# A change to a kernel

A Trainium2 kernel in raw Bass. Each change is traced through the code before it is run; then its result is given, and at the end why.

## The inputs

From the reference program:

~~~python
kernel_name = 'mk_lm_tower_d1_tok_ids512_r4_8582a1'
~~~

The reference program's inputs, by name, type and shape:

~~~text
x: int32 [8, 256]
L0_tok_weight: float32 [8000, 128]
L0_attn_Wx: float32 [512, 128]
L0_attn_bx: float32 [512]
L0_attn_Wfx: float32 [512, 128]
L0_attn_bfx: float32 [512]
L0_attn_Wslice: float32 [32, 64]
L0_attn_bslice: float32 [32]
L0_attn_Wq: float32 [64, 64]
L0_attn_Wk: float32 [64, 64]
L0_attn_Wv: float32 [64, 64]
L0_attn_Wout: float32 [128, 512]
L0_attn_bout: float32 [128]
L0_attn_temperature: float32 [1, 8, 1, 1]
L0_ffn_Wq: float32 [512, 128]
L0_ffn_bq: float32 [512]
L0_ffn_ln_g: float32 [64]
L0_ffn_ln_b: float32 [64]
L0_ffn_keys0: float32 [64, 32]
L0_ffn_keys1: float32 [64, 32]
L0_ffn_expert_down: float32 [4096, 128]
L0_ffn_expert_up: float32 [4096, 128]
~~~

## The kernel

This version passes the check below. Parts that the changes do not touch are left out, as marked.

~~~python
import concourse.bass as bass
import concourse.mybir as mybir
from contextlib import ExitStack
def tower_program(nc, ids, tok, wx, wfxT, wsT, bxT, bfx, bslice, attn_wq, attn_wk, attn_wv, woutT, bout,
                  temperature, ffn_wqT, bq, ln_g, ln_b, keys0, keys1, downT, up, out):
    F32, I32 = mybir.dt.float32, mybir.dt.int32
    ALU, ACT, AX = mybir.AluOpType, mybir.ActivationFunctionType, mybir.AxisListType.X
    ds = bass.ds
    P = 128
    TILES = ids.shape[1]
    D = tok.shape[1]
    TPB = 2
    BATCHES = TILES // TPB
    H = temperature.shape[1]
    DH = wsT.shape[0]
    M = wsT.shape[1]
    HM = H * M
    CH = HM // P
    HPC = H // CH
    INNER = H * DH
    PK = keys0.shape[0]
    HALF = keys0.shape[1]
    K = 16
    HS = 2 * H
    E = 2 * PK
    LO = 16
    HI = E // LO
    EPS = 1e-5
    IDX = 7
    UNIT = float(2 ** 23) * 1000 / 1024
    ONE = float(2 ** 23)
    TOP = 2 ** 31 - 2 ** 24
    LEAST = 2.0 ** -126
    RECTS = [(0, 1, 0, 16), (1, 16, 0, 1), (1, 2, 1, 8), (2, 8, 1, 2), (2, 5, 2, 5)]
    NC = sum((a1 - a0) * (b1 - b0) for a0, a1, b0, b1 in RECTS)
    GRP = 4
    NG = P // GRP // 4
    ctx = ExitStack()
    with ctx:
        def sb(name, shape, dt=F32):
            return ctx.enter_context(nc.sbuf_tensor(name, shape, dt))
        def ps(name, shape=(P, 512)):
            return ctx.enter_context(nc.psum_tensor(name, list(shape), F32))
        def sem(name):
            return ctx.enter_context(nc.semaphore(name))
        ident = sb("ident", [P, P])
        ones = sb("ones", [1, P])
        idx_iota = sb("idx_iota", [P, PK], I32)
        lo_iota = sb("lo_iota", [P, LO])
        hi_iota = sb("hi_iota", [P, HI])
        eps_c = sb("eps_c", [P, HS])
        mhalf_c = sb("mhalf_c", [P, HS])
        top_c = sb("top_c", [P, H], I32)
        one_bias = sb("one_bias", [P, 1])
        exp_bias = sb("exp_bias", [P, 1])
        spare = sb("spare", [P, 2])
        ids_sb = sb("ids_sb", [P, TILES], I32)
        wx_sb = sb("wx_sb", [DH, H, D])
        wfxT_sb = sb("wfxT_sb", [D, INNER])
        wsT_sb = sb("wsT_sb", [DH, M])
        bxT_sb = sb("bxT_sb", [DH, H])
        bfx_sb = sb("bfx_sb", [1, INNER])
        bsl_sb = sb("bsl_sb", [1, M])
        aq_sb = sb("aq_sb", [DH, DH])
        ak_sb = sb("ak_sb", [DH, DH])
        av_sb = sb("av_sb", [DH, DH])
        wout_sb = sb("wout_sb", [DH, H, D])
        bout_sb = sb("bout_sb", [1, D])
        temp_sb = sb("temp_sb", [P, H])
        rtemp = sb("rtemp", [P, H])
        lw = sb("lw", [D, HM])
        lb = sb("lb", [1, HM])
        mqk = sb("mqk", [DH, DH])
        vw = sb("vw", [DH, H, D])
        wqT_sb = sb("wqT_sb", [D, H, DH])
        bq_sb = sb("bq_sb", [1, H, DH])
        g_sb = sb("g_sb", [P, DH])
        b_sb = sb("b_sb", [P, DH])
        wmean = sb("wmean", [P, 2, H])
        wqc = sb("wqc", [D, H, DH])
        bqc = sb("bqc", [1, H, DH])
        wqg = sb("wqg", [D, H, DH])
        bqg = sb("bqg", [1, H, DH])
        k_raw = sb("k_raw", [PK, 2, HALF])
        k_sq = sb("k_sq", [PK, 2, HALF])
        k_ss = sb("k_ss", [PK, 2])
        k_rn = sb("k_rn", [PK, 2])
        k_unit = sb("k_unit", [PK, 2, 2, HALF])
        kb = sb("kb", [P, 4, PK])
        downT_sb = sb("downT_sb", [D, E])
        up_sb = sb("up_sb", [E, D])
        h_all = sb("h_all", [P, TILES, D])
        gate = sb("gate", [P, TILES, E])
        a_st = sb("a_st", [P, TPB, 6])
        a_mv = sb("a_mv", [P, TPB, 2])
        a_rs = sb("a_rs", [P, TPB])
        a_x = sb("a_x", [P, TPB, D + 1])
        a_xT = sb("a_xT", [P, TPB, P])
        a_mx = sb("a_mx", [P, TPB * H])
        a_e = sb("a_e", [P, TPB * H, M])
        a_sum = sb("a_sum", [P, TPB * H])
        a_rsum = sb("a_rsum", [P, TPB * H])
        a_sw = sb("a_sw", [P, TPB, HM])
        a_swT = sb("a_swT", [P, CH, TPB * P])
        a_den = sb("a_den", [P, CH])
        a_rden = sb("a_rden", [P, CH])
        a_sn = sb("a_sn", [P, CH, D + 1])
        a_snT = sb("a_snT", [P, HM])
        a_nnT = sb("a_nnT", [1, HM])
        a_stT = sb("a_stT", [DH, HM])
        a_uT = sb("a_uT", [DH, HM])
        a_sv = sb("a_sv", [P, CH, D])
        a_smx = sb("a_smx", [P, CH])
# ... lines 114 to 134 left out
        q_n = sb("q_n", [P, HS, HALF])
        q_nT = sb("q_nT", [P, 4, P])
        y = [sb(f"y{k}", [P, HS * PK], I32) for k in range(2)]
        key = sb("key", [P, HS, PK])
        keym = sb("keym", [P, HS, PK])
        best = [sb(f"best{k}", [P, HS, K]) for k in range(2)]
        base = [sb(f"base{k}", [P, HS], I32) for k in range(2)]
        based = sb("based", [P, H], I32)
        rel = sb("rel", [P, HS, K], I32)
        cand = sb("cand", [P, H, NC], I32)
        candc = sb("candc", [P, H, NC])
        candm = sb("candm", [P, H, NC])
        win = sb("win", [P, H, K])
        valb = sb("valb", [P, H * K], I32)
        hlb = sb("hlb", [P, 2, H * K], I32)
        wexp = [sb(f"wexp{k}", [P, H, K]) for k in range(2)]
        hl = [sb(f"hl{k}", [P, 2, H * K]) for k in range(2)]
# ... lines 152 to 164 left out
        pM = ps("pM")
        pQ = ps("pQ")
        pS = ps("pS", [P, 1024])
        pT = ps("pT")
        loaded = sem("loaded"); ids_in = sem("ids_in"); gathered0 = sem("gathered0"); gathered = sem("gathered")
        pc = sem("pc"); setup_v = sem("setup_v"); setup_p = sem("setup_p"); setup_t = sem("setup_t")
        setup_a = sem("setup_a")
        A = {n: sem("a_" + n + "_done") for n in (
            "st", "mv", "t", "rs", "x", "xTp", "xT", "lg", "mx", "sub", "exp", "sum", "rsum", "sw", "s", "swTp", "swT",
            "den", "rden", "sn", "snTp", "snT", "stp", "stT", "up", "uT", "scp", "smx", "ssub", "sexp", "ssum",
            "srs", "at", "atT", "pp", "p", "op", "h2")}
        F = {n: sem("f_" + n + "_done") for n in (
            "st", "mv", "t", "rs", "x2", "x2Tp", "x2T", "q", "inner", "sq", "gate", "ss", "t1", "t2", "rq", "qr", "q1",
            "sq2", "ss2", "t3", "rn", "qn", "qnTp", "qnT", "sc", "y")}
        S = {n: sem("s_" + n + "_done") for n in (
            "key", "first", "mask", "second", "base", "based", "rel", "cand", "clamp", "wfirst", "wmask", "wsecond",
            "dec", "wexp", "hl", "wsum", "wrec", "wn", "t3p", "t3", "ohl", "ohh", "ohw", "sctp", "sct",
            "act", "actTp", "actT", "mix", "res")}
        spilled = sem("spilled")
        wacc_in = [sem(f"wacc_in{k}") for k in range(2)]
        stored = [sem(f"stored{k}") for k in range(2)]
        LOADS = [(wx_sb[:, :, :], wx.rearrange("(h d) i -> d h i", d=DH)), (wsT_sb[:, :], wsT), (bxT_sb[:, :], bxT),
                 (bsl_sb[:, :], bslice), (temp_sb[:, :], temperature.partition_broadcast(P)),
                 (aq_sb[:, :], attn_wq), (ak_sb[:, :], attn_wk), (av_sb[:, :], attn_wv),
                 (wout_sb[:, :, :], woutT.rearrange("(h i) o -> i h o", i=DH)), (wfxT_sb[:, :], wfxT),
                 (bfx_sb[:, :], bfx), (bout_sb[:, :], bout),
                 (wqT_sb[:, :, :], ffn_wqT.rearrange("p (h d) -> p h d", d=DH)),
                 (bq_sb[:, :, :], bq.rearrange("p (h d) -> p h d", d=DH)),
                 (g_sb[:, :], ln_g.partition_broadcast(P)), (b_sb[:, :], ln_b.partition_broadcast(P)),
                 (k_raw[:, 0, :], keys0), (k_raw[:, 1, :], keys1), (downT_sb[:, :], downT), (up_sb[:, :], up[0:E, :])]
        ALL_LOADED = 16 * len(LOADS)
        FIRST, LAST = -1, BATCHES + 1
        LOOP0, LOOP1 = 3, BATCHES - 1
        def by_group(row):
            return row.rearrange("p (g n) -> p n g", g=GRP).unsqueeze(2).broadcast_to([P, P // GRP, HI, GRP])
        def stages(i, k):
            if i is None:
                return True, True, True, True, True, True
            t = [2 * i + k - n for n in range(5)]
            return (i + 1 < BATCHES, *[0 <= x < TILES for x in t])
        scratch = [nc.dram_tensor(f"scratch{k}", [P, E], F32, kind="Internal").ap() for k in range(2)]
        block = ctx.enter_context(nc.Block())
        @block.sync
        def _(sp):
            sp.dma_start(ids_sb[:, :], ids).then_inc(ids_in, 16)
            for dst, src in LOADS:
                sp.dma_start(dst, src).then_inc(loaded, 16)
            def slot(i, k, on):
                _, _, _, _, sc_on, mix_on = on
                t3_, t4 = 2 * i + k - 3, 2 * i + k - 4
                if mix_on:
                    sp.wait_ge(S["res"], t4 + 1)
                    sp.dma_start(out[ds(t4 * P, P), :], res[k][:, :]).then_inc(stored[k], 16)
                if sc_on:
                    kk = 1 - k
                    sp.wait_ge(S["sct"], t3_ + 1)
                    sp.wait_ge(S["act"], max(t3_ - 1, 0) if isinstance(t3_, int) else t3_ - 1)
                    for g in range(GRP):
                        sp.dma_start(
                            scratch[kk].rearrange("(g c j) (h l) -> g (j h) c l", g=GRP, c=NG, l=LO)[g],
                            sct[g:P:GRP, :, g * LO:(g + 1) * LO]).then_inc(spilled, 16)
                    sp.wait_ge(spilled, 16 * GRP * (t3_ + 1))
                    sp.dma_start(wacc[kk][:, :], scratch[kk]).then_inc(wacc_in[kk], 16)
            for i in range(FIRST, LOOP0):
                for k in range(2):
                    slot(i, k, stages(i, k))
            with sp.Fori(LOOP0, LOOP1) as i:
                for k in range(2):
                    slot(i, k, stages(None, k))
            for i in range(LOOP1, LAST + 1):
                for k in range(2):
                    slot(i, k, stages(i, k))
            for k in range(2):
                sp.wait_ge(stored[k], 16 * (TILES // 2))
        @block.gpsimd
        def _(gp):
            G = nc.gpsimd
# ... lines 242 to 246 left out
            for t in range(TILES):
                G.indirect_dma_start(h_all[:, t, :], None, tok[:, :],
                                     bass.IndirectOffsetOnAxis(ap=ids_sb[:, t:t + 1], axis=0)).then_inc(
                                         gathered0 if t < TPB else gathered, 16)
                if t == TPB - 1:
                    G.iota(idx_iota[:, :], [[1, PK]], 0, 0)
# ... lines 253 to 257 left out
                    gp.wait_ge(pc, 3)
                    gp.wait_ge(setup_v, 1)
                    G.tensor_tensor(k_rn[:, :], k_ss[:, :], mhalf_c[0:PK, 0:2], ALU.pow).then_inc(setup_p, 1)
            def slot(i, k, on):
                att, q_on, _, pair_on, sc_on, mix_on = on
                b = i + 1
                t0, t2, t3_, t4 = 2 * i + k, 2 * i + k - 2, 2 * i + k - 3, 2 * i + k - 4
                if mix_on:
                    gp.wait_ge(wacc_in[k], 16 * (i - 1))
                    gp.wait_ge(F["gate"], i - 1)
                    gp.wait_ge(S["actTp"], t4)
                    G.tensor_tensor(act[:, :], wacc[k][:, :], gate[:, ds(t4, 1), :], ALU.mult).then_inc(S["act"], 1)
                if q_on:
                    gp.wait_ge(F["mv"], t0 + 1)
# ... lines 272 to 279 left out
                if pair_on:
# ... lines 281 to 283 left out
                    gp.wait_ge(S["base"], t2 + 1)
                    G.tensor_tensor(based[:, :], bs[:, :, 1], top_c[:, :], ALU.subtract).then_inc(S["based"], 1)
                    G.tensor_tensor(rl[:, :, 0, :], bt[:, :, 0, :],
                                    bs[:, :, 0:1].broadcast_to([P, H, K]), ALU.subtract)
                    gp.wait_ge(S["based"], t2 + 1)
                    G.tensor_tensor(rl[:, :, 1, :], bt[:, :, 1, :],
                                    based[:, :].unsqueeze(2).broadcast_to([P, H, K]), ALU.subtract
                                    ).then_inc(S["rel"], 1)
                    gp.wait_ge(S["rel"], t2 + 1)
                    gp.wait_ge(S["clamp"], t2)
                    at = 0
                    for n, (a0, a1, b0, b1) in enumerate(RECTS):
                        na, nb = a1 - a0, b1 - b0
                        o = cand[:, :, at:at + na * nb].rearrange("p h (a b) -> p h a b", b=nb)
                        ins = G.tensor_tensor(
                            o, rl[:, :, 0, a0:a1].unsqueeze(3).broadcast_to([P, H, na, nb]),
                            rl[:, :, 1, b0:b1].unsqueeze(2).broadcast_to([P, H, na, nb]), ALU.add)
                        at += na * nb
                    ins.then_inc(S["cand"], 1)
                if sc_on:
# ... lines 304 to 307 left out
                    G.tensor_tensor(wn[:, :, :], wexp[kk][:, :, :],
                                    wrec[:, :].unsqueeze(2).broadcast_to([P, H, K]), ALU.mult).then_inc(S["wn"], 1)
                if q_on:
                    gp.wait_ge(pc, 3)
                    gp.wait_ge(F["ss"], t0 + 1)
                    G.tensor_scalar(q_t[:, :], q_ss[:, :], 1.0 / DH, EPS, ALU.mult, ALU.add).then_inc(F["t1"], 1)
                    gp.wait_ge(F["t1"], t0 + 1)
                    G.tensor_tensor(q_rs[:, :], q_t[:, :], mhalf_c[:, 0:H], ALU.pow).then_inc(F["rq"], 1)
                    gp.wait_ge(F["qr"], t0 + 1)
                    G.tensor_tensor(q_1[:, :, :], q_r[:, :, :], b_sb[:, :].unsqueeze(1).broadcast_to([P, H, DH]),
                                    ALU.add).then_inc(F["q1"], 1)
                if att and k == 0:
                    gp.wait_ge(A["rsum"], b + 1)
                    G.tensor_tensor(a_sw[:, :, :].rearrange("p t (h m) -> p (t h) m", m=M), a_e[:, :, :],
                                    a_rsum[:, :].unsqueeze(2).broadcast_to([P, TPB * H, M]),
                                    ALU.mult).then_inc(A["sw"], 1)
                if sc_on:
                    gp.wait_ge(S["ohh"], t3_ + 1)
                    gp.wait_ge(S["sctp"], t3_)
                    G.tensor_tensor(ohw[:, :, :, :], ohh[:, :, :, :], by_group(t3[:, 0, :]), ALU.mult).then_inc(S["ohw"], 1)
                if q_on:
                    gp.wait_ge(F["ss2"], t0 + 1)
                    G.tensor_tensor(q_rn[:, :], q_ss2[:, :], mhalf_c[:, :], ALU.pow).then_inc(F["rn"], 1)
                    gp.wait_ge(F["rn"], t0 + 1)
                    G.tensor_tensor(q_n[:, :, :], q_1[:, :, :].rearrange("p h (s d) -> p (h s) d", d=HALF),
                                    q_rn[:, :].unsqueeze(2).broadcast_to([P, HS, HALF]),
                                    ALU.mult).then_inc(F["qn"], 1)
            for i in range(FIRST, LOOP0):
                for k in range(2):
                    slot(i, k, stages(i, k))
            with gp.Fori(LOOP0, LOOP1) as i:
                for k in range(2):
                    slot(i, k, stages(None, k))
            for i in range(LOOP1, LAST + 1):
                for k in range(2):
                    slot(i, k, stages(i, k))
        @block.vector
        def _(dv):
            V = nc.vector
            V.memset(ones[:, :], 1.0)
            V.memset(one_bias[:, :], ONE)
            V.memset(exp_bias[:, :], -float(TOP >> IDX) / UNIT)
            V.memset(kb[:, :, :], 0.0)
            for k in range(TPB):
                V.memset(a_x[:, k, D:D + 1], 1.0)
            dv.wait_ge(loaded, ALL_LOADED)
            V.tensor_tensor(k_sq[:, :, :], k_raw[:, :, :], k_raw[:, :, :], ALU.mult).then_inc(setup_t, 1)
            dv.wait_ge(setup_t, 1)
            V.tensor_reduce(k_rn[:, :], k_sq[:, :, :], AX, ALU.add).then_inc(setup_t, 1)
            dv.wait_ge(setup_t, 2)
            V.tensor_scalar(k_ss[:, :], k_rn[:, :], 1e-24, None, ALU.max).then_inc(setup_v, 1)
            V.reciprocal(rtemp[:, :], temp_sb[:, :])
            V.tensor_reduce(wmean[:, 0, :], wqT_sb[:, :, :], AX, ALU.add)
            V.tensor_reduce(wmean[0:1, 1, :], bq_sb[:, :, :], AX, ALU.add).then_inc(setup_t, 1)
            dv.wait_ge(setup_t, 3)
            V.tensor_scalar(wmean[:, 0, :], wmean[:, 0, :], 1.0 / DH, None, ALU.mult)
            V.tensor_scalar(wmean[0:1, 1, :], wmean[0:1, 1, :], 1.0 / DH, None, ALU.mult).then_inc(setup_t, 1)
            dv.wait_ge(setup_t, 4)
            V.tensor_tensor(wqc[:, :, :], wqT_sb[:, :, :], wmean[:, 0, :].unsqueeze(2).broadcast_to([D, H, DH]),
                            ALU.subtract)
            V.tensor_tensor(bqc[:, :, :], bq_sb[:, :, :], wmean[0:1, 1, :].unsqueeze(2).broadcast_to([1, H, DH]),
                            ALU.subtract).then_inc(setup_t, 1)
            dv.wait_ge(setup_t, 5)
            V.tensor_tensor(wqg[:, :, :], wqc[:, :, :], g_sb[:, :].unsqueeze(1).broadcast_to([D, H, DH]), ALU.mult)
            V.tensor_tensor(bqg[:, :, :], bqc[:, :, :], g_sb[0:1, :].unsqueeze(1).broadcast_to([1, H, DH]),
                            ALU.mult)
            dv.wait_ge(setup_p, 1)
            for s in range(2):
                for r in range(2):
                    V.tensor_scalar(k_unit[:, r, s, :], k_raw[:, s, :], k_rn[:, s:s + 1], None,
                                    ALU.mult).then_inc(setup_v, 1)
            dv.wait_ge(setup_a, 1)
            V.tensor_tensor(lw[:, :].rearrange("p (h m) -> p h m", m=M),
                            pA[:, 0:HM].rearrange("p (h m) -> p h m", m=M),
                            rtemp[:, :].unsqueeze(2).broadcast_to([D, H, M]), ALU.mult)
            V.tensor_tensor(lb[:, :].rearrange("p (h m) -> p h m", m=M),
                            pB[0:1, 0:HM].rearrange("p (h m) -> p h m", m=M),
                            rtemp[0:1, :].unsqueeze(2).broadcast_to([1, H, M]), ALU.mult)
            V.tensor_copy(mqk[:, :], pC[0:DH, 0:DH])
            for n in range(2):
                V.tensor_copy(vw[:, 4 * n:4 * n + 4, :], pS[0:DH, 512 * n:512 * n + 512].rearrange(
                    "p (h o) -> p h o", o=D))
            for n in range(4):
                last = V.tensor_copy(kb[32 * n:32 * n + 32, n, :], pQ[32 * n:32 * n + 32, 0:PK])
            last.then_inc(setup_v, 1)
            def att_stats(b):
                dv.wait_ge(gathered0, 16 * TPB)
                if not isinstance(b, int) or b > 0:
                    dv.wait_ge(gathered, 16 * (TILES - TPB))
                for k in range(TPB):
                    last = V.bn_stats(a_st[:, k, :], h_all[:, ds(b * TPB + k, 1), :])
                last.then_inc(A["st"], 1)
                dv.wait_ge(A["st"], b + 1)
                V.memset(spare[:, 0:1], 0.0)
                for k in range(TPB):
                    last = V.bn_aggr(a_mv[:, k, :], a_st[:, k, :])
                last.then_inc(A["mv"], 1)
            def att_norm(b):
                dv.wait_ge(A["rs"], b + 1)
                for k in range(TPB):
                    last = V.tensor_scalar(a_x[:, k, 0:D], h_all[:, ds(b * TPB + k, 1), :].squeeze(1), a_mv[:, k, 0:1],
                                           a_rs[:, k:k + 1], ALU.subtract, ALU.mult)
                last.then_inc(A["x"], 1)
            lg = pB[:, :].rearrange("p (g m) -> p g m", m=M)
            def att_max(b):
                dv.wait_ge(A["lg"], b + 1)
                V.tensor_reduce(a_mx[:, :], lg, AX, ALU.max).then_inc(A["mx"], 1)
            def att_sub(b):
                dv.wait_ge(A["mx"], b + 1)
                V.tensor_tensor(a_e[:, :, :], lg, a_mx[:, :].unsqueeze(2).broadcast_to([P, TPB * H, M]),
                                ALU.subtract).then_inc(A["sub"], 1)
            def att_sum(b):
                dv.wait_ge(A["exp"], b + 1)
                V.tensor_reduce(a_sum[:, :], a_e[:, :, :], AX, ALU.add).then_inc(A["sum"], 1)
            def att_rsum(b):
                dv.wait_ge(A["sum"], b + 1)
                V.reciprocal(a_rsum[:, :], a_sum[:, :]).then_inc(A["rsum"], 1)
            sl = pC[:, 0:CH * (D + 1)].rearrange("p (c d) -> p c d", d=D + 1)
            def att_token(b):
                dv.wait_ge(A["s"], b + 1)
                V.tensor_scalar(a_den[:, :], sl[:, :, D], EPS, None, ALU.add).then_inc(A["den"], 1)
                dv.wait_ge(A["den"], b + 1)
                V.reciprocal(a_rden[:, :], a_den[:, :]).then_inc(A["rden"], 1)
                dv.wait_ge(A["rden"], b + 1)
                V.tensor_tensor(a_sn[:, :, :], sl, a_rden[:, :].unsqueeze(2).broadcast_to([P, CH, D + 1]),
                                ALU.mult).then_inc(A["sn"], 1)
            scp = pA[:, 256:256 + CH * M].rearrange("p (c m) -> p c m", m=M)
            def att_smax(b):
                dv.wait_ge(A["scp"], b + 1)
                V.tensor_reduce(a_smx[:, :], scp, AX, ALU.max).then_inc(A["smx"], 1)
                dv.wait_ge(A["smx"], b + 1)
                V.tensor_tensor(a_se[:, :, :], scp, a_smx[:, :].unsqueeze(2).broadcast_to([P, CH, M]),
                                ALU.subtract).then_inc(A["ssub"], 1)
            def att_ssum(b):
                dv.wait_ge(A["sexp"], b + 1)
                V.tensor_reduce(a_ssum[:, :], a_se[:, :, :], AX, ALU.add).then_inc(A["ssum"], 1)
                dv.wait_ge(A["ssum"], b + 1)
                V.reciprocal(a_srs[:, :], a_ssum[:, :]).then_inc(A["srs"], 1)
            def att_probs(b):
                dv.wait_ge(A["srs"], b + 1)
                V.tensor_tensor(a_at[:, :, :], a_se[:, :, :], a_srs[:, :].unsqueeze(2).broadcast_to([P, CH, M]),
                                ALU.mult).then_inc(A["at"], 1)
                dv.wait_ge(A["at"], b + 1)
                V.transpose(a_atT[:, :, :].rearrange("p c m -> p (c m)"),
                            a_at[:, :, :].rearrange("p c m -> p (c m)")).then_inc(A["atT"], 1)
            def att_residual(b):
                dv.wait_ge(A["op"], b + 1)
                hb = h_all[:, ds(b * TPB, TPB), :]
                V.tensor_tensor(hb, pB[:, 0:TPB * D].rearrange("p (t d) -> p t d", d=D), hb,
                                ALU.add).then_inc(A["h2"], 1)
            def slot(i, k, on):
# ... lines 459 to 480 left out
                if q_on:
                    dv.wait_ge(F["rs"], t0 + 1)
                    V.tensor_scalar(x2[k][:, :], h_all[:, ds(t0, 1), :].squeeze(1), l_mv[k][:, 0:1], l_rs[k][:, :],
                                    ALU.subtract, ALU.mult).then_inc(F["x2"], 1)
                if sc_on:
                    dv.wait_ge(S["wsum"], t3_ + 1)
# ... lines 487 to 489 left out
                if list_on:
                    dv.wait_ge(setup_v, 6)
                    dv.wait_ge(S["key"], t1 + 1)
                    for l in range(HS // 2):
# ... lines 494 to 510 left out
                if pair_on:
                    dv.wait_ge(S["cand"], t2 + 1)
                    V.tensor_scalar(candc[:, :, :], cand[:, :, :].bitcast(F32), LEAST, None,
                                    ALU.max).then_inc(S["clamp"], 1)
                    dv.wait_ge(setup_v, 6)
                    dv.wait_ge(S["clamp"], t2 + 1)
                    for h in range(H):
                        last = V.max(win[:, h, 0:8], candc[:, h, :])
                    last.then_inc(S["wfirst"], 1)
                if q_on:
                    dv.wait_ge(F["rq"], t0 + 1)
                    V.tensor_tensor(q_r[:, :, :], pS[:, 0:INNER].rearrange("p (h d) -> p h d", d=DH),
                                    q_rs[:, :].unsqueeze(2).broadcast_to([P, H, DH]), ALU.mult).then_inc(F["qr"], 1)
                if sc_on:
                    dv.wait_ge(S["t3"], t3_ + 1)
# ... lines 526 to 556 left out
                if pair_on:
                    dv.wait_ge(S["wfirst"], t2 + 1)
                    for h in range(H):
                        last = V.scalar_tensor_tensor(candm[:, h, :], candc[:, h, :], win[:, h, 7:8],
                                                      candc[:, h, :], ALU.is_lt, ALU.mult)
                        if h == 1 and q_on:
                            dv.wait_ge(F["t3"], t0 + 1)
# ... lines 564 to 568 left out
                if list_on:
                    dv.wait_ge(setup_v, 6)
                    dv.wait_ge(S["mask"], t1 + 1)
                    for l in range(HS):
                        last = V.max(best[kk][:, l, 8:16], keym[:, l, :])
                    last.then_inc(S["second"], 1)
                if pair_on:
                    dv.wait_ge(setup_v, 6)
                    dv.wait_ge(S["wmask"], t2 + 1)
                    for h in range(H):
# ... lines 579 to 582 left out
                if list_on:
                    dv.wait_ge(S["second"], t1 + 1)
                    V.tensor_scalar(
                        base[kk][:, :], best[kk][:, :, 0].bitcast(I32), -2 ** IDX, None,
                        ALU.bitwise_and).then_inc(S["base"], 1)
                if pair_on:
                    wi = win[:, :, :].bitcast(I32).rearrange("p h n -> p (h n)")
                    dv.wait_ge(S["wsecond"], t2 + 1)
                    V.tensor_scalar(valb[:, :], wi, IDX, None, ALU.logical_shift_right)
# ... lines 592 to 595 left out
            for i in range(FIRST, LOOP0):
                for k in range(2):
                    slot(i, k, stages(i, k))
            with dv.Fori(LOOP0, LOOP1) as i:
                for k in range(2):
                    slot(i, k, stages(None, k))
            for i in range(LOOP1, LAST + 1):
                for k in range(2):
                    slot(i, k, stages(i, k))
        @block.tensor
        def _(pe):
            T = nc.tensor
            def row_bias(o, row, n):
                return T.matmul(o, ones[0:1, 0:n], row, start=False, stop=True)
            pe.wait_ge(loaded, ALL_LOADED)
            pe.wait_ge(setup_v, 1)
            for h in range(H):
                T.matmul(pA[:, h * M:(h + 1) * M], wx_sb[:, h, :], wsT_sb[:, :], start=True, stop=True)
            for h in range(H):
                o = pB[0:1, h * M:(h + 1) * M]
                T.matmul(o, bxT_sb[:, h:h + 1], wsT_sb[:, :], start=True, stop=False)
                T.matmul(o, ones[0:1, 0:1], bsl_sb[:, :], start=False, stop=True)
            T.matmul(pC[0:DH, 0:DH], aq_sb[:, :], ak_sb[:, :], start=True, stop=True)
            for n in range(2):
                T.matmul(pS[0:DH, 512 * n:512 * n + 512], av_sb[:, :], wout_sb[:, 4 * n:4 * n + 4, :],
                         start=True, stop=True)
            pe.wait_ge(setup_v, 5)
            pe.wait_ge(pc, 2)
            T.transpose(pQ[:, 0:PK], k_unit[:, :, :, :].rearrange("p r s d -> p (r s d)"),
                        ident[0:PK, 0:PK]).then_inc(setup_a, 1)
            pe.wait_ge(setup_v, 6)
            def att_xT(b):
                pe.wait_ge(A["x"], b + 1)
                for k in range(TPB):
                    last = T.transpose(pA[:, k * P:(k + 1) * P], a_x[:, k, 0:D], ident[:, :])
                last.then_inc(A["xTp"], 1)
            def att_logits(b):
                pe.wait_ge(A["xT"], b + 1)
                for k in range(TPB):
                    o = pB[:, k * HM:(k + 1) * HM]
                    T.matmul(o, a_xT[:, k, :], lw[:, :], start=True, stop=False)
                    last = row_bias(o, lb[:, :], P)
                last.then_inc(A["lg"], 1)
            def att_slice(b):
                pe.wait_ge(A["sw"], b + 1)
                for c in range(CH):
                    for k in range(TPB):
                        last = T.matmul(pC[:, c * (D + 1):(c + 1) * (D + 1)], a_sw[:, k, c * P:(c + 1) * P],
                                        a_x[:, k, :], start=(k == 0), stop=(k == TPB - 1))
                last.then_inc(A["s"], 1)
                for c in range(CH):
                    for k in range(TPB):
                        last = T.transpose(pB[:, (c * TPB + k) * P:(c * TPB + k + 1) * P],
                                           a_sw[:, k, c * P:(c + 1) * P], ident[:, :])
                last.then_inc(A["swTp"], 1)
            def att_snT(b):
                pe.wait_ge(A["sn"], b + 1)
                for c in range(CH):
                    T.transpose(pA[:, c * P:(c + 1) * P], a_sn[:, c, 0:D], ident[:, :])
                    last = T.matmul(pA[0:1, 256 + c * P:256 + (c + 1) * P], a_sn[:, c, D:D + 1], ident[:, :],
                                    start=True, stop=True)
                last.then_inc(A["snTp"], 1)
            def att_st(b):
                pe.wait_ge(setup_v, 6)
                pe.wait_ge(A["snT"], b + 1)
                for h in range(H):
                    o = pC[0:DH, h * M:(h + 1) * M]
                    T.matmul(o, wfxT_sb[:, h * DH:(h + 1) * DH], a_snT[:, h * M:(h + 1) * M], start=True, stop=False)
                    last = T.matmul(o, bfx_sb[0:1, h * DH:(h + 1) * DH], a_nnT[0:1, h * M:(h + 1) * M],
                                    start=False, stop=True)
                last.then_inc(A["stp"], 1)
            def att_uv(b):
                pe.wait_ge(setup_v, 6)
                pe.wait_ge(A["stT"], b + 1)
                T.matmul(pC[0:DH, 256:512], mqk[:, :], a_stT[:, :], start=True, stop=True)
                for h in range(H):
                    c, j = divmod(h, HPC)
                    last = T.matmul(pA[32 * j:32 * j + 32, c * D:(c + 1) * D], a_stT[:, h * M:(h + 1) * M],
                                    vw[:, h, :], start=True, stop=True)
                last.then_inc(A["up"], 1)
            def att_scores(b):
                pe.wait_ge(setup_v, 6)
                pe.wait_ge(A["uT"], b + 1)
                for h in range(H):
                    c, j = divmod(h, HPC)
                    last = T.matmul(pA[32 * j:32 * j + 32, 256 + c * M:256 + (c + 1) * M],
                                    a_uT[:, h * M:(h + 1) * M], a_stT[:, h * M:(h + 1) * M], start=True, stop=True)
                last.then_inc(A["scp"], 1)
            def att_mix(b):
                pe.wait_ge(setup_v, 6)
                pe.wait_ge(A["atT"], b + 1)
                for h in range(H):
                    c, j = divmod(h, HPC)
                    last = T.matmul(pC[32 * j:32 * j + 32, c * D:(c + 1) * D], a_atT[32 * j:32 * j + 32, c, :],
                                    a_sv[32 * j:32 * j + 32, c, :], start=True, stop=True)
                last.then_inc(A["pp"], 1)
            def att_out(b):
                pe.wait_ge(A["p"], b + 1)
                for k in range(TPB):
                    o = pB[:, k * D:(k + 1) * D]
                    for c in range(CH):
                        T.matmul(o, a_swT[:, c, k * P:(k + 1) * P], a_p[:, c, :], start=(c == 0), stop=False)
                    last = row_bias(o, bout_sb[:, :], P)
                last.then_inc(A["op"], 1)
            def slot(i, k, on):
                att, q_on, _, _, sc_on, mix_on = on
                b = i + 1
                t0, t3_, t4 = 2 * i + k, 2 * i + k - 3, 2 * i + k - 4
                if mix_on:
                    pe.wait_ge(S["act"], t4 + 1)
                    T.transpose(pT[:, 384:512], act[:, :], ident[:, :]).then_inc(S["actTp"], 1)
                if q_on:
                    if k == 0:
                        pe.wait_ge(F["gate"], i)
                    pe.wait_ge(F["x2"], t0 + 1)
                    T.transpose(pM[:, 0:P], x2[k][:, :], ident[:, :]).then_inc(F["x2Tp"], 1)
                if att and k == 0:
                    att_xT(b)
                if mix_on:
                    pe.wait_ge(S["actT"], t4 + 1)
                    T.matmul(pT[:, 384:512], actT[:, :], up_sb[:, :], start=True, stop=True).then_inc(S["mix"], 1)
                if q_on:
                    pe.wait_ge(F["x2T"], t0 + 1)
                    T.matmul(pQ[:, :], x2T[k][:, :], wqc[:, :, :], start=True, stop=False)
                    row_bias(pQ[:, :], bqc[:, :, :], P)
                    pe.wait_ge(F["y"], t0)
                    T.matmul(pS[:, 0:INNER], x2T[k][:, :], wqg[:, :, :], start=True, stop=False)
                    row_bias(pS[:, 0:INNER], bqg[:, :, :], P).then_inc(F["q"], 1)
                    T.matmul(pM[:, P + k * P:2 * P + k * P], x2T[k][:, :], downT_sb[:, :],
                             start=True, stop=True).then_inc(F["inner"], 1)
                if att and k == 0:
                    att_logits(b)
                if sc_on:
                    pe.wait_ge(S["wn"], t3_ + 1)
                    pe.wait_ge(S["hl"], t3_ + 1)
                    pe.wait_ge(S["sct"], t3_)
                    pe.wait_ge(S["res"], t4 + 1 if mix_on else 0)
                    T.transpose(pT[:, 0:P], wn[:, :, :].rearrange("p h n -> p (h n)"), ident[:, :])
                    for n in range(2):
                        last = T.transpose(pT[:, (n + 1) * P:(n + 2) * P], hl[1 - k][:, n, :], ident[:, :])
                    last.then_inc(S["t3p"], 1)
                if att and k == 0:
                    att_slice(b)
                    att_snT(b) if not (q_on or sc_on) else None
                if att and k == 1:
                    att_st(b)
                    att_uv(b)
                    att_scores(b)
                if q_on:
                    pe.wait_ge(F["qn"], t0 + 1)
                    for c in range(4):
                        last = T.transpose(pQ[:, c * P:(c + 1) * P],
                                           q_n[:, 4 * c:4 * c + 4, :].rearrange("p l d -> p (l d)"), ident[:, :])
                    last.then_inc(F["qnTp"], 1)
                if sc_on:
                    pe.wait_ge(S["ohw"], t3_ + 1)
                    pe.wait_ge(S["ohl"], t3_ + 1)
                    for c in range(NG):
                        for j in range(4):
                            first = c * 4 + j
                            last = T.matmul(pT[32 * j:32 * j + 32, c * GRP * LO:(c + 1) * GRP * LO],
                                            ohw[:, first, :, :].rearrange("p h g -> p (h g)"),
                                            ohl[:, first:P:P // GRP, :], start=True, stop=True)
                    last.then_inc(S["sctp"], 1)
                if q_on:
                    pe.wait_ge(F["qnT"], t0 + 1)
                    for c in range(4):
                        last = T.matmul(pS[:, c * 256:(c + 1) * 256], q_nT[:, c, :], kb[:, :, :],
                                        start=True, stop=True)
                    last.then_inc(F["sc"], 1)
                if att and k == 0 and (q_on or sc_on):
                    att_snT(b)
                if att and k == 1:
                    att_mix(b)
                    att_out(b)
            for i in range(FIRST, LOOP0):
                for k in range(2):
                    slot(i, k, stages(i, k))
            with pe.Fori(LOOP0, LOOP1) as i:
                for k in range(2):
                    slot(i, k, stages(None, k))
# ... lines 777 to 780 left out
        def _(ac):
            C = nc.scalar
            def copy(o, i_):
                return C.activation(o, i_, ACT.Copy)
            def att_xT(b):
                ac.wait_ge(A["xTp"], b + 1)
                copy(a_xT[:, :, :].rearrange("p t n -> p (t n)"), pA[:, 0:TPB * P]).then_inc(A["xT"], 1)
            def att_exp(b):
                ac.wait_ge(A["sub"], b + 1)
                C.activation(a_e[:, :, :], a_e[:, :, :], ACT.Exp).then_inc(A["exp"], 1)
            def att_swT(b):
                ac.wait_ge(A["swTp"], b + 1)
                copy(a_swT[:, :, :].rearrange("p c n -> p (c n)"), pB[:, :]).then_inc(A["swT"], 1)
            def att_snT(b):
                ac.wait_ge(A["snTp"], b + 1)
                copy(a_snT[:, :], pA[:, 0:HM])
                copy(a_nnT[:, :], pA[0:1, 256:256 + HM]).then_inc(A["snT"], 1)
            def att_stT(b):
                ac.wait_ge(A["stp"], b + 1)
                copy(a_stT[:, :], pC[0:DH, 0:HM]).then_inc(A["stT"], 1)
            def att_uT(b):
                ac.wait_ge(A["up"], b + 1)
                copy(a_uT[:, :], pC[0:DH, 256:512])
                copy(a_sv[:, :, :].rearrange("p c d -> p (c d)"), pA[:, 0:CH * D]).then_inc(A["uT"], 1)
            def att_sexp(b):
                ac.wait_ge(A["ssub"], b + 1)
                C.activation(a_se[:, :, :], a_se[:, :, :], ACT.Exp, scale=DH ** -0.5).then_inc(A["sexp"], 1)
            def att_p(b):
                ac.wait_ge(A["pp"], b + 1)
                copy(a_p[:, :, :].rearrange("p c d -> p (c d)"), pC[:, 0:CH * D]).then_inc(A["p"], 1)
            def slot(i, k, on):
# ... lines 812 to 848 left out
                if q_on:
                    ac.wait_ge(F["qnTp"], t0 + 1)
                    copy(q_nT[:, :, :].rearrange("p c t -> p (c t)"), pQ[:, :]).then_inc(F["qnT"], 1)
                if sc_on:
                    ac.wait_ge(S["sctp"], t3_ + 1)
# ... lines 854 to 880 left out
def kernel(**inputs):
# ... lines 882 to 887 left out
    B, N = x.shape
    D = a["L0_tok_weight"].shape[1]
    P, DH, PK = 128, a["L0_attn_Wslice"].shape[1], a["L0_ffn_keys0"].shape[0]
# ... lines 891 to 902 left out
    for name, v in arrays:
        v = np.ascontiguousarray(v)
        feed[name + "_dram"] = v
        args.append(nc.dram_tensor(name + "_dram", v.shape, mb.dt.from_np(v.dtype), kind="ExternalInput").ap())
    args.append(nc.dram_tensor("out_dram", (B * N, D), mb.dt.float32, kind="ExternalOutput").ap())
# ... lines 908 to 911 left out
~~~

## The check

Each version is built for the chip and then run in the instruction-level simulator with its race detector on. The run must end, and the outputs must be finite and agree with the reference within bounds. A version can fail by a data race, a semaphore race, a deadlock, NaN or inf, wrong values, a read of memory that it has not written, or a refusal by the build. The simulator fills memory that was never written with NaN and refuses most reads of bytes that still belong to an earlier tile.

## Change 1, to the kernel above

~~~diff
--- before.py
+++ after.py
@@ -3,7 +3,7 @@
 from contextlib import ExitStack
 def tower_program(nc, ids, tok, wx, wfxT, wsT, bxT, bfx, bslice, attn_wq, attn_wk, attn_wv, woutT, bout,
                   temperature, ffn_wqT, bq, ln_g, ln_b, keys0, keys1, downT, up, out):
-    F32, I32 = mybir.dt.float32, mybir.dt.int32
+    F32, I32, BF16 = mybir.dt.float32, mybir.dt.int32, mybir.dt.bfloat16
     ALU, ACT, AX = mybir.AluOpType, mybir.ActivationFunctionType, mybir.AxisListType.X
     ds = bass.ds
     P = 128
@@ -35,6 +35,8 @@
     NC = sum((a1 - a0) * (b1 - b0) for a0, a1, b0, b1 in RECTS)
     GRP = 4
     NG = P // GRP // 4
+    BQC, BQG, BLG, BOUT = 0, INNER, 2 * INNER, 2 * INNER + HM
+    ROWS = BOUT + D
     ctx = ExitStack()
     with ctx:
         def sb(name, shape, dt=F32):
@@ -44,7 +46,11 @@
         def sem(name):
             return ctx.enter_context(nc.semaphore(name))
         ident = sb("ident", [P, P])
-        ones = sb("ones", [1, P])
+        ones = sb("ones", [1, 1])
+        pick = sb("pick", [96, P], BF16)
+        rows = sb("rows", [1, ROWS])
+        rest = sb("rest", [1, 2, ROWS])
+        parts = sb("parts", [96, ROWS], BF16)
         idx_iota = sb("idx_iota", [P, PK], I32)
         lo_iota = sb("lo_iota", [P, LO])
         hi_iota = sb("hi_iota", [P, HI])
@@ -65,11 +71,9 @@
         ak_sb = sb("ak_sb", [DH, DH])
         av_sb = sb("av_sb", [DH, DH])
         wout_sb = sb("wout_sb", [DH, H, D])
-        bout_sb = sb("bout_sb", [1, D])
         temp_sb = sb("temp_sb", [P, H])
         rtemp = sb("rtemp", [P, H])
         lw = sb("lw", [D, HM])
-        lb = sb("lb", [1, HM])
         mqk = sb("mqk", [DH, DH])
         vw = sb("vw", [DH, H, D])
         wqT_sb = sb("wqT_sb", [D, H, DH])
@@ -78,15 +82,13 @@
         b_sb = sb("b_sb", [P, DH])
         wmean = sb("wmean", [P, 2, H])
         wqc = sb("wqc", [D, H, DH])
-        bqc = sb("bqc", [1, H, DH])
         wqg = sb("wqg", [D, H, DH])
-        bqg = sb("bqg", [1, H, DH])
         k_raw = sb("k_raw", [PK, 2, HALF])
         k_sq = sb("k_sq", [PK, 2, HALF])
         k_ss = sb("k_ss", [PK, 2])
         k_rn = sb("k_rn", [PK, 2])
         k_unit = sb("k_unit", [PK, 2, 2, HALF])
-        kb = sb("kb", [P, 4, PK])
+        kb = sb("kb", [P, 2, PK])
         downT_sb = sb("downT_sb", [D, E])
         up_sb = sb("up_sb", [E, D])
         h_all = sb("h_all", [P, TILES, D])
@@ -187,7 +189,7 @@
                  (bsl_sb[:, :], bslice), (temp_sb[:, :], temperature.partition_broadcast(P)),
                  (aq_sb[:, :], attn_wq), (ak_sb[:, :], attn_wk), (av_sb[:, :], attn_wv),
                  (wout_sb[:, :, :], woutT.rearrange("(h i) o -> i h o", i=DH)), (wfxT_sb[:, :], wfxT),
-                 (bfx_sb[:, :], bfx), (bout_sb[:, :], bout),
+                 (bfx_sb[:, :], bfx), (rows[:, BOUT:ROWS], bout),
                  (wqT_sb[:, :, :], ffn_wqT.rearrange("p (h d) -> p h d", d=DH)),
                  (bq_sb[:, :, :], bq.rearrange("p (h d) -> p h d", d=DH)),
                  (g_sb[:, :], ln_g.partition_broadcast(P)), (b_sb[:, :], ln_b.partition_broadcast(P)),
@@ -344,10 +346,15 @@
         @block.vector
         def _(dv):
             V = nc.vector
+            bqc = rows[:, BQC:BQC + INNER].rearrange("p (h d) -> p h d", d=DH)
+            bqg = rows[:, BQG:BQG + INNER].rearrange("p (h d) -> p h d", d=DH)
+            brow = rows[:, BLG:BLG + HM].rearrange("p (h m) -> p h m", m=M)
             V.memset(ones[:, :], 1.0)
+            V.memset(pick[:, :], 0.0)
+            V.memset(parts[:, :], 0.0)
+            V.memset(kb[:, :, :], 0.0)
             V.memset(one_bias[:, :], ONE)
             V.memset(exp_bias[:, :], -float(TOP >> IDX) / UNIT)
-            V.memset(kb[:, :, :], 0.0)
             for k in range(TPB):
                 V.memset(a_x[:, k, D:D + 1], 1.0)
             dv.wait_ge(loaded, ALL_LOADED)
@@ -365,11 +372,11 @@
             dv.wait_ge(setup_t, 4)
             V.tensor_tensor(wqc[:, :, :], wqT_sb[:, :, :], wmean[:, 0, :].unsqueeze(2).broadcast_to([D, H, DH]),
                             ALU.subtract)
-            V.tensor_tensor(bqc[:, :, :], bq_sb[:, :, :], wmean[0:1, 1, :].unsqueeze(2).broadcast_to([1, H, DH]),
+            V.tensor_tensor(bqc, bq_sb[:, :, :], wmean[0:1, 1, :].unsqueeze(2).broadcast_to([1, H, DH]),
                             ALU.subtract).then_inc(setup_t, 1)
             dv.wait_ge(setup_t, 5)
             V.tensor_tensor(wqg[:, :, :], wqc[:, :, :], g_sb[:, :].unsqueeze(1).broadcast_to([D, H, DH]), ALU.mult)
-            V.tensor_tensor(bqg[:, :, :], bqc[:, :, :], g_sb[0:1, :].unsqueeze(1).broadcast_to([1, H, DH]),
+            V.tensor_tensor(bqg, bqc, g_sb[0:1, :].unsqueeze(1).broadcast_to([1, H, DH]),
                             ALU.mult)
             dv.wait_ge(setup_p, 1)
             for s in range(2):
@@ -380,15 +387,25 @@
             V.tensor_tensor(lw[:, :].rearrange("p (h m) -> p h m", m=M),
                             pA[:, 0:HM].rearrange("p (h m) -> p h m", m=M),
                             rtemp[:, :].unsqueeze(2).broadcast_to([D, H, M]), ALU.mult)
-            V.tensor_tensor(lb[:, :].rearrange("p (h m) -> p h m", m=M),
+            V.tensor_tensor(brow,
                             pB[0:1, 0:HM].rearrange("p (h m) -> p h m", m=M),
-                            rtemp[0:1, :].unsqueeze(2).broadcast_to([1, H, M]), ALU.mult)
+                            rtemp[0:1, :].unsqueeze(2).broadcast_to([1, H, M]), ALU.mult).then_inc(setup_t, 1)
+            dv.wait_ge(setup_t, 6)
+            for n in range(3):
+                V.memset(pick[32 * n:32 * n + 1, :], 1.0)
+                left = rows[:, :] if n == 0 else rest[:, n - 1, :]
+                V.tensor_copy(parts[32 * n:32 * n + 1, :], left).then_inc(setup_t, 1)
+                if n < 2:
+                    dv.wait_ge(setup_t, 7 + 2 * n)
+                    V.tensor_tensor(rest[:, n, :], left, parts[32 * n:32 * n + 1, :],
+                                    ALU.subtract).then_inc(setup_t, 1)
+                    dv.wait_ge(setup_t, 8 + 2 * n)
             V.tensor_copy(mqk[:, :], pC[0:DH, 0:DH])
             for n in range(2):
                 V.tensor_copy(vw[:, 4 * n:4 * n + 4, :], pS[0:DH, 512 * n:512 * n + 512].rearrange(
                     "p (h o) -> p h o", o=D))
             for n in range(4):
-                last = V.tensor_copy(kb[32 * n:32 * n + 32, n, :], pQ[32 * n:32 * n + 32, 0:PK])
+                last = V.tensor_copy(kb[32 * n:32 * n + 32, n % 2, :], pQ[32 * n:32 * n + 32, 0:PK])
             last.then_inc(setup_v, 1)
             def att_stats(b):
                 dv.wait_ge(gathered0, 16 * TPB)
@@ -605,8 +622,8 @@
         @block.tensor
         def _(pe):
             T = nc.tensor
-            def row_bias(o, row, n):
-                return T.matmul(o, ones[0:1, 0:n], row, start=False, stop=True)
+            def row_bias(o, at, n):
+                return T.matmul(o, pick[:, :], parts[:, at:at + n], start=False, stop=True)
             pe.wait_ge(loaded, ALL_LOADED)
             pe.wait_ge(setup_v, 1)
             for h in range(H):
@@ -634,7 +651,7 @@
                 for k in range(TPB):
                     o = pB[:, k * HM:(k + 1) * HM]
                     T.matmul(o, a_xT[:, k, :], lw[:, :], start=True, stop=False)
-                    last = row_bias(o, lb[:, :], P)
+                    last = row_bias(o, BLG, HM)
                 last.then_inc(A["lg"], 1)
             def att_slice(b):
                 pe.wait_ge(A["sw"], b + 1)
@@ -695,7 +712,7 @@
                     o = pB[:, k * D:(k + 1) * D]
                     for c in range(CH):
                         T.matmul(o, a_swT[:, c, k * P:(k + 1) * P], a_p[:, c, :], start=(c == 0), stop=False)
-                    last = row_bias(o, bout_sb[:, :], P)
+                    last = row_bias(o, BOUT, D)
                 last.then_inc(A["op"], 1)
             def slot(i, k, on):
                 att, q_on, _, _, sc_on, mix_on = on
@@ -717,10 +734,10 @@
                 if q_on:
                     pe.wait_ge(F["x2T"], t0 + 1)
                     T.matmul(pQ[:, :], x2T[k][:, :], wqc[:, :, :], start=True, stop=False)
-                    row_bias(pQ[:, :], bqc[:, :, :], P)
+                    row_bias(pQ[:, :], BQC, INNER)
                     pe.wait_ge(F["y"], t0)
                     T.matmul(pS[:, 0:INNER], x2T[k][:, :], wqg[:, :, :], start=True, stop=False)
-                    row_bias(pS[:, 0:INNER], bqg[:, :, :], P).then_inc(F["q"], 1)
+                    row_bias(pS[:, 0:INNER], BQG, INNER).then_inc(F["q"], 1)
                     T.matmul(pM[:, P + k * P:2 * P + k * P], x2T[k][:, :], downT_sb[:, :],
                              start=True, stop=True).then_inc(F["inner"], 1)
                 if att and k == 0:
@@ -760,8 +777,10 @@
                 if q_on:
                     pe.wait_ge(F["qnT"], t0 + 1)
                     for c in range(4):
-                        last = T.matmul(pS[:, c * 256:(c + 1) * 256], q_nT[:, c, :], kb[:, :, :],
-                                        start=True, stop=True)
+                        for n in range(2):
+                            at = (n * 4 + c) * 2 * PK
+                            last = T.matmul(pS[:, at:at + 2 * PK], q_nT[64 * n:64 * n + 64, c, :],
+                                            kb[64 * n:64 * n + 64, :, :], start=True, stop=True)
                     last.then_inc(F["sc"], 1)
                 if att and k == 0 and (q_on or sc_on):
                     att_snT(b)
~~~

### Trace

1. Hunks in order.
- `BF16` and the constants `BQC, BQG, BLG, BOUT`, `ROWS` are added.
- `ones` shrinks to [1, 1]; `pick` [96, P] bf16, `rows` [1, ROWS], `rest` [1, 2, ROWS] and `parts` [96, ROWS] bf16 appear.
- `bout_sb`, `lb`, `bqc`, `bqg` leave; `kb` becomes [P, 2, PK].
- The `bout` load goes to `rows[:, BOUT:ROWS]`.
- Vector setup: views into `rows`, new memsets, `bqc`/`bqg`/`brow` written there, one more `setup_t` increment, and a three-trip loop filling `pick`, `parts`, `rest`. `kb` blocks go to column `n % 2`.
- `row_bias` takes an offset; its four call sites change (banks pB, pQ, pS).
- The score matmul is split into two 64-row halves over pS.

2. Sizes. pQ's 512 columns hold INNER, and `pC[0:DH, 256:512]` holds HM = 256. With H = 8 this gives DH = 64, M = 32, CH = 2, HPC = 4 and HALF = 32. The old `c * 256` step with four PK columns gives PK = 64; E = 128, D = 128. Then BQG = 512, BLG = 1024, BOUT = 1280, ROWS = 1408.

3. Space. Growth is 5632 + 11264 + 2816 + 256 bytes, less 508 + 512 + 1024 + 4096 + 512, about 13 KiB per partition. The total cannot be formed, because some allocations are left out, but the printed large buffers leave wide room below 208 KiB.

4. Old names. Is `ones` still read wider than one element? The remaining printed use is `ones[0:1, 0:1]` in setup, behind `setup_v >= 1`, after its memset. Printed uses of `lb`, `bout_sb` and the old tiles are all rewritten; left-out lines cannot be judged.

5. Who fills `rows`? Columns 1280:1408 come by DMA before `dv.wait_ge(loaded, ALL_LOADED)`; the list length is unchanged, so that count holds. Columns 0:512 come from `bqc`, followed by the increment to 5 and the wait for 5; 512:1024 from `bqg`; 1024:1280 from `brow`, whose increment makes 6. `dv.wait_ge(setup_t, 6)` waits on the last of these in vector order. All 1408 columns are written before the first copy.

6. Loop counts. n = 0: the copy makes 7, wait 7, the subtract makes 8, wait 8. n = 1: the copy makes 9, wait 9, the subtract makes 10, wait 10. n = 2: the copy makes 11 and the `if` is skipped. Each wait needs every increment issued so far, all from one queue. No deadlock and no ambiguous wait here.

7. Zeros. `pick` and `parts` are cleared over 96 partitions before the first `setup_t` wait, and the rows written later are 0, 32, 64. So rows 1–31, 33–63 and 65–95 read as 0, not NaN. PE first calls `row_bias` after `pe.wait_ge(setup_v, 6)`; the sixth increment sits on the last `kb` copy, behind all the `parts` copies on the vector queue.

8. Operands of the loop, one instruction at a time. The memsets start at partitions 0, 32, 64 and have no input. The copy reads partition 0 and writes partition 32 * n; it has one input, and the Trainium skill's Vector engine page judges input and output start quadrants separately, so a shifted output is not itself forbidden.

The subtract is `V.tensor_tensor(rest[:, n, :], left, parts[32 * n:32 * n + 1, :], ALU.subtract)`.
- n = 0: `left` is `rows[:, :]`, partition 0; in1 is `parts[0:1, :]`, partition 0. They agree.
- n = 1: `left` is `rest[:, 0, :]`, partition 0, since `rest` has one partition; in1 is `parts[32:33, :]`, partition 32. Two SBUF tensor inputs start in different quadrants.

9. What does that cost? Two rules bear on it.
The first is the hang between an instruction with such inputs and a later vector instruction. In the Trainium skill (VectorE: DVE Perf Modes) a wait on the first removes the exposure; `dv.wait_ge(setup_t, 8 + 2 * n)` is 10 at n = 1 and waits on exactly this subtract before another vector instruction. The hang is closed.
The second is separate: the same page says the compiler back end compares the start partitions of the SBUF inputs of `tensor_tensor` and refuses the instruction, error NCC_IBIR297, when they differ. A wait does not alter start partitions. Nothing printed copies the second part back to partition 0 before the subtract. The check builds for the chip, so this is a candidate refusal, independent of schedule. Whether this build runs that verifier is not shown.

10. Remaining places: `row_bias`. Stationary `pick` is [96, 128], moving `parts[:, at:at + n]` is [96, n], both bf16; n is 512, 512, 256 and 128. Output is [128, n] fp32 in one bank. With `start=False` it adds where the preceding `start=True` matmul set the bits over the same columns. Three bf16 pieces carry about 24 bits of the bias, so the values stay close.

11. Score matmul. `q_nT[64 * n:64 * n + 64, c, :]` and `kb[64 * n:64 * n + 64, :, :]` share start partition 0 or 64, with 128 output columns. Do different row tiles share a PSUM bank, which the skill's PSUM page forbids? n = 0 writes `at` = 0, 128, 256, 384: bank 0. n = 1 writes 512, 640, 768, 896: bank 1. Each row tile has its own bank. The last matmul carries `F["sc"]`, and the TensorE page states that matmuls complete in order.

12. List order. Old column block: list l = 4c + j. New: block (n * 4 + c) * 2 + s, holding j = 2n + s. For c = 1, n = 0 the lists 4, 5 land at blocks 2, 3. So heads are permuted from 2c + n to 4n + c while s stays innermost. `kb` column `n % 2` equals s, since `k_unit` is ordered (r s d), and its off blocks stay 0. Are heads told apart later? The printed pair steps treat every head alike, and the keys are shared; the one-hot matmul contracts over (h n). A permutation changes only summation order there. The score and list code is partly left out.

13. pS reuse. `pe.wait_ge(F["qnT"], t0 + 1)` follows `qn`, `q1`, `qr`, so the vector read of `pS[:, 0:INNER]` is over before bank 0 is rewritten. Bank 1's previous reader is behind `pe.wait_ge(F["y"], t0)`. Both hold.

14. Weighing. Synchronisation, zero fill, banks and head order close as far as the lines are printed. What does not close is the n = 1 subtract, whose SBUF inputs start at partitions 0 and 32; by the stated back-end rule it is refused before anything runs. The expected result is a build refusal. The reservation is that if the verifier is not part of this build, the wait for 10 removes the hang and the version should pass.

Verdict before the run: the build refuses it (chance of passing: 44 in 100).

### Result

The version passed the check.

## Why change 1 passed

A near version failed with a data race:

~~~text
PsumBankConflict: PSUM bank conflict (core 0): PE WRITE(pS) and the earlier PE WRITE(pS) both use PSUM bank 5, partitions 0-31, and nothing orders them: the earlier instruction is PE instruction #118 and engine PE is only synchronized with PE instructions through #117. PSUM collision: two Tensor Engine matmuls from different row tiles (stationary operands at SBUF partitions 0 and 32, tiling mode 32x128) write the same PSUM bank quadrant (partitions 0-127 and 0-127) without ordering. The PE array runs different row tiles of one tiling mode concurrently; on trn2 this is NRT error 1004 (PSUM_COLLISION) at 4 or more fp32 columns per matmul and silently wrong sums at 1-2 columns.
[cut]
~~~

From that version to this one:

~~~diff
--- before.py
+++ after.py
@@ -89,5 +89,5 @@
         k_rn = sb("k_rn", [PK, 2])
         k_unit = sb("k_unit", [PK, 2, 2, HALF])
-        kb = sb("kb", [P, PK])
+        kb = sb("kb", [P, 2, PK])
         downT_sb = sb("downT_sb", [D, E])
         up_sb = sb("up_sb", [E, D])
@@ -353,4 +353,5 @@
             V.memset(pick[:, :], 0.0)
             V.memset(parts[:, :], 0.0)
+            V.memset(kb[:, :, :], 0.0)
             V.memset(one_bias[:, :], ONE)
             V.memset(exp_bias[:, :], -float(TOP >> IDX) / UNIT)
@@ -404,5 +405,7 @@
                 V.tensor_copy(vw[:, 4 * n:4 * n + 4, :], pS[0:DH, 512 * n:512 * n + 512].rearrange(
                     "p (h o) -> p h o", o=D))
-            V.tensor_copy(kb[:, :], pQ[:, 0:PK]).then_inc(setup_v, 1)
+            for n in range(4):
+                last = V.tensor_copy(kb[32 * n:32 * n + 32, n % 2, :], pQ[32 * n:32 * n + 32, 0:PK])
+            last.then_inc(setup_v, 1)
             def att_stats(b):
                 dv.wait_ge(gathered0, 16 * TPB)
@@ -774,9 +777,9 @@
                 if q_on:
                     pe.wait_ge(F["qnT"], t0 + 1)
-                    for c in (0, 2, 1, 3):
-                        for n in range(4):
-                            l = 4 * c + n
-                            last = T.matmul(pS[:, l * PK:(l + 1) * PK], q_nT[32 * n:32 * n + 32, c, :],
-                                            kb[32 * n:32 * n + 32, :], start=True, stop=True)
+                    for c in range(4):
+                        for n in range(2):
+                            at = (n * 4 + c) * 2 * PK
+                            last = T.matmul(pS[:, at:at + 2 * PK], q_nT[64 * n:64 * n + 64, c, :],
+                                            kb[64 * n:64 * n + 64, :, :], start=True, stop=True)
                     last.then_inc(F["sc"], 1)
                 if att and k == 0 and (q_on or sc_on):
~~~

The place that could break is the split score matmul. `q_nT[64 * n:64 * n + 64, c, :]` makes two row tiles, at partitions 0 and 64. The PSUM page says two different row tiles must not write one bank at once. `at = (n * 4 + c) * 2 * PK` keeps them apart: with PK = 64, n = 0 writes columns 0 to 511 of `pS` and n = 1 writes 512 to 1023. Each row tile owns one 512-column bank.

The near version used `l = 4 * c + n`, with a row tile for each of four n. At c = 0, n = 0 and n = 1 write columns 0 to 63 and 64 to 127, the same bank. The message names `pS`, bank 5 and stationary operands at partitions 0 and 32; in the printed code only the score matmuls write `pS` from those two row tiles, so the pair is an n = 0 and an n = 1 matmul. Swapping c to (0, 2, 1, 3) alternates banks between groups, not within one.

The two-column `kb`, its zero fill and the `n % 2` copies let each 64-row tile serve two lists. In the kernel before change 1, `q_nT[:, c, :]` spans all 128 rows, so there was only one row tile.

On a chip. No chip run of this version is shown, and a pass in the simulator leaves that open.

The trace in hindsight. Step 14 went wrong. Step 8 correctly found `rest[:, 0, :]` at partition 0 against `parts[32:33, :]`, and step 9 correctly closed the hang with `dv.wait_ge(setup_t, 8 + 2 * n)`, which waits for 10 at n = 1. Step 14 then treated the refusal NCC_IBIR297 as decisive, though step 9 had noted that nothing shows this build running that verifier.

The Vector engine page says the compiler back end refuses such a `tensor_tensor`, and this build accepted it. What the printed code supported was the hang rule alone, met by the wait right after the subtract.

The real risk was handled in step 11, whose bank split is right. The passing version does contain the mismatched starts of step 8; they simply were not a fault under this check.

To carry over. When a full-height matmul is split into row tiles, list the PSUM bank quadrants written by each row tile and check that no two row tiles of one tiling mode write the same one without ordering. For a `tensor_tensor` whose SBUF inputs start in different quadrants, look for a wait on it, an explicit drain or a held instruction before a later vector instruction can hang with it, and count a back-end refusal as certain only where the build is known to run that check.
